# A change to a kernel

A Trainium2 kernel in Tile. Each change is traced through the code before it is run; then its result is given, and at the end why.

## The kernel

This version passes the check below.

~~~python
from contextlib import ExitStack
import concourse.bass as bass
import concourse.tile as tile
from concourse import mybir
from concourse.masks import make_identity
from concourse._compat import with_exitstack
F32 = mybir.dt.float32
U32 = mybir.dt.uint32
I32 = mybir.dt.int32
BF16 = mybir.dt.bfloat16
AF = mybir.ActivationFunctionType
ALU = mybir.AluOpType
AX = mybir.AxisListType
P = 128
CW = 512
RES = 6
TOPK = 4
BJ = 64
KC = 126
OOB = 4095
LN_EPS = 1e-5
DIST_EPS = 1e-10
DEG_EPS = 1e-6
@with_exitstack
def kernel_body(
    ctx: ExitStack,
    tc: tile.TileContext,
    x: bass.AP,
    adjT: bass.AP,
    w1: bass.AP,
    b1: bass.AP,
    w2: bass.AP,
    b2: bass.AP,
    w_att: bass.AP,
    a_att: bass.AP,
    w_lap_t: bass.AP,
    b_lap: bass.AP,
    w_cat_t: bass.AP,
    b_cat: bass.AP,
    out: bass.AP,
):
    nc = tc.nc
    N, D = x.shape
    assert D == P
    T = (N + P - 1) // P
    C = (N + CW - 1) // CW
    FULL = N // P
    LAST = N - FULL * P
    NQ = T
    S = T - RES
    NB = (N + BJ - 1) // BJ
    HALF = N // 2
    pw = [min(P, N - t * P) for t in range(T)]
    cw = [min(CW, N - c * CW) for c in range(C)]
    chunk_tiles = [range(c * 4, min(T, c * 4 + 4)) for c in range(C)]
    const = ctx.enter_context(tc.tile_pool(name="const", bufs=1))
    big = ctx.enter_context(tc.tile_pool(name="big", bufs=1))
    stream = ctx.enter_context(tc.tile_pool(name="stream", bufs=3))
    small = ctx.enter_context(tc.tile_pool(name="small", bufs=3))
    psum = ExitStack()
    acc_pool = psum.enter_context(tc.tile_pool(name="acc", bufs=6, space=bass.MemoryType.PSUM))
    mis_pool = psum.enter_context(tc.tile_pool(name="mis", bufs=2, space=bass.MemoryType.PSUM))
    dram = ctx.enter_context(tc.tile_pool(name="dram", bufs=1, space=bass.MemoryType.DRAM))
    def acc_tile():
        return acc_pool.tile([P, CW], F32, tag="acc", name="acc")
    def mis_tile():
        return mis_pool.tile([P, CW], F32, tag="mis", name="mis")
    def load_strip(rows):
        s = stream.tile([P, N], F32, tag="strip", name="strip")
        nc.sync.dma_start(s[: pw[rows], :], adjT[rows * P : rows * P + pw[rows], :])
        return s
    res = big.tile([P, RES, N], F32, tag="res", name="res")
    for i in range(S, T):
        nc.sync.dma_start(res[: pw[i], i - S, :], adjT[i * P : i * P + pw[i], :])
    xs = big.tile([P, T, D], F32, tag="xs", name="xs")
    if LAST:
        nc.gpsimd.memset(xs[:, FULL, :], 0.0)
        nc.scalar.dma_start(xs[:LAST, FULL, :], x[FULL * P :, :])
    nc.scalar.dma_start(xs[:, :FULL, :], x[: FULL * P, :].rearrange("(t p) d -> p t d", p=P))
    ident = const.tile([P, P], F32, tag="ident", name="ident")
    make_identity(nc, ident)
    ones = const.tile([P, 1], F32, tag="ones", name="ones")
    nc.vector.memset(ones, 1.0)
    def load_const(src, cols, name):
        t = const.tile([P, cols], F32, tag=name, name=name)
        nc.scalar.dma_start(t, src)
        return t
    def load_rows(src, cols, name):
        return load_const(bass.AP(tensor=src.tensor, offset=src.offset, ap=[[0, P], [1, cols]]), cols, name)
    w1_sb = load_const(w1, D, "w1")
    w2_sb = load_const(w2, D, "w2")
    wa_sb = load_const(w_att, D, "w_att")
    wl_sb = load_const(w_lap_t, D, "w_lap")
    wx_sb = load_const(w_cat_t[:D, :], D, "w_cat_x")
    wh_sb = load_const(w_cat_t[D:, :], D, "w_cat_h")
    b1_sb = load_rows(b1, D, "b1")
    b2_sb = load_rows(b2, D, "b2")
    bl_sb = load_rows(b_lap, D, "b_lap")
    bc_sb = load_rows(b_cat, D, "b_cat")
    a_sb = load_rows(a_att, 2 * D, "a_att")
    hT = big.tile([P, N], F32, tag="hT", name="hT")
    mv = const.tile([P, T, 2], F32, tag="mv", name="mv")
    nc.vector.memset(mv, 1.0)
    def evacuate(n, dst, src):
        if n % 2:
            nc.scalar.copy(dst, src)
        else:
            nc.vector.tensor_copy(dst, src)
    def adj_times(y, done, lead):
        lead = dict(lead)
        accs = [acc_tile() for _ in range(C)]
        def add(c, i, src, first, last):
            nc.tensor.matmul(
                accs[c][:, : cw[c]], lhsT=y[: pw[i], i, :], rhs=src[: pw[i], c * CW : c * CW + cw[c]],
                start=first, stop=last,
            )
        for n, i in enumerate(list(lead) + [i for i in range(S) if i not in lead]):
            src = lead[i] if i in lead else load_strip(i)
            for c in range(C):
                add(c, i, src, n == 0, False)
        for c in range(C):
            for i in range(S, T):
                add(c, i, res[:, i - S, :], False, i == T - 1)
            nc.scalar.copy(hT[:, c * CW : c * CW + cw[c]], accs[c][:, : cw[c]])
            done(c, chunk_tiles[c])
    def load_panel(g, c):
        s = stream.tile([P, 4, CW], F32, tag="strip", name="part")
        nc.sync.dma_start(
            s[:, :, : cw[c]],
            adjT[g * 4 * P : (g + 1) * 4 * P, c * CW : c * CW + cw[c]].rearrange("(t p) k -> p t k", p=P),
        )
        return s
    def by_panels(weights, done, tick=None):
        for c in range(C):
            w = cw[c]
            acc = acc_tile()
            for i in range(T):
                if i < S:
                    if i % 4 == 0:
                        part = load_panel(i // 4, c)
                    src = part[:, i % 4, :w]
                else:
                    src = res[: pw[i], i - S, c * CW : c * CW + w]
                lhsT = weights(i)
                nc.tensor.matmul(
                    acc[: lhsT.shape[-1], :w], lhsT=lhsT, rhs=src, start=(i == 0), stop=(i == T - 1 and tick is None)
                )
                if i == T - 1:
                    done(c, acc)
                if tick is not None:
                    tick()
    def into_hT(then):
        def done(c, acc):
            nc.scalar.copy(hT[:, c * CW : c * CW + cw[c]], acc[:, : cw[c]])
            then(c, chunk_tiles[c])
        return done
    def rows_of(y):
        return lambda i: y[: pw[i], i, :]
    def inv_sqrt(dst, src):
        nc.scalar.activation(dst, src, AF.Sqrt)
        nc.vector.reciprocal(dst, dst)
    def scale_rows(dst, src, s, ts):
        t0, t1 = ts[0], ts[-1] + 1
        nc.vector.tensor_mul(
            dst[:, t0:t1, :], src[:, t0:t1, :], s[:, t0:t1, None].to_broadcast([P, t1 - t0, D])
        )
    def add_bias(b):
        nc.vector.tensor_add(xs, xs, b[:, None, :].to_broadcast([P, T, D]))
    def normalize(ts, xs):
        t0, t1 = ts[0], ts[-1] + 1
        for t in ts:
            st = small.tile([P, 6], F32, tag="st", name="st")
            nc.vector.bn_stats(st[: pw[t]], xs[: pw[t], t, :])
            nc.vector.bn_aggr(mv[: pw[t], t, :], st[: pw[t]])
        rstd = small.tile([P, 4], F32, tag="rstd", name="rstd")
        nc.vector.tensor_scalar_add(rstd[:, : t1 - t0], mv[:, t0:t1, 1], LN_EPS)
        inv_sqrt(rstd[:, : t1 - t0], rstd[:, : t1 - t0])
        for t in ts:
            nc.vector.tensor_scalar(
                xs[: pw[t], t, :], xs[: pw[t], t, :], mv[: pw[t], t, 0:1], rstd[: pw[t], t - t0 : t - t0 + 1],
                op0=ALU.subtract, op1=ALU.mult,
            )
    def rows_from(dst, col, ts, exp_scale=None):
        ts = list(ts)
        for g in range(0, len(ts), 4):
            grp = ts[g : g + 4]
            ps = mis_tile()
            w = 0
            for t in grp:
                nc.tensor.transpose(
                    ps[:, w : w + pw[t]], col[: pw[t], t : t + 1].to_broadcast([pw[t], P]), ident[: pw[t], : pw[t]]
                )
                w += pw[t]
            if exp_scale is None:
                evacuate(g // 4, dst[:, g * P : g * P + w], ps[:, :w])
            else:
                nc.scalar.activation(dst[:, g * P : g * P + w], ps[:, :w], AF.Exp, scale=exp_scale)
    def linear(t, wgt):
        po = mis_tile()
        nc.tensor.matmul(po[: pw[t], :D], lhsT=hT[:, t * P : t * P + pw[t]], rhs=wgt, start=True, stop=True)
        return po
    deg = const.tile([P, T], F32, tag="deg", name="deg")
    nc.vector.memset(deg, 1.0)
    with tc.tile_pool(name="degp", bufs=1) as degp:
        colsum = degp.tile([P, N], F32, tag="colsum", name="colsum")
        nc.vector.tensor_add(colsum, res[:, 0, :], res[:, 1, :])
        held = {}
        for i in [*range(S + 2, T), *range(S)]:
            src = res[:, i - S, :] if i >= S else load_strip(i)
            if i < S:
                held[i] = src
            nc.vector.tensor_add(colsum[: pw[i]], colsum[: pw[i]], src[: pw[i], :])
        dps = mis_tile()
        for t in range(T):
            nc.tensor.matmul(
                dps[: pw[t], t : t + 1], lhsT=colsum[:, t * P : t * P + pw[t]], rhs=ones, start=True, stop=True
            )
        nc.vector.tensor_copy(deg[:, :FULL], dps[:, :FULL])
        if LAST:
            nc.vector.tensor_copy(deg[:LAST, FULL : FULL + 1], dps[:LAST, FULL : FULL + 1])
    dinv = const.tile([P, T], F32, tag="dinv", name="dinv")
    inv_sqrt(dinv, deg)
    y = big.tile([P, T, D], F32, tag="y", name="y")
    scale_rows(y, xs, dinv, range(T))
    d2inv = const.tile([P, T], F32, tag="d2inv", name="d2inv")
    att1 = ctx.enter_context(tc.tile_pool(name="att1", bufs=1))
    rr = att1.tile([P, T], F32, tag="rr", name="rr")
    cc = att1.tile([P, T], F32, tag="cc", name="cc")
    e_r = att1.tile([P, T], F32, tag="e_r", name="e_r")
    f_r = att1.tile([P, T], F32, tag="f_r", name="f_r")
    f_out = att1.tile([P, T], F32, tag="f_out", name="f_out")
    jidx = att1.tile([P, NQ], U32, tag="jidx", name="jidx")
    csort = att1.tile([P, NQ], F32, tag="csort", name="csort")
    g_col = att1.tile([P, NQ], F32, tag="g_col", name="g_col")
    g_inv = att1.tile([P, NQ], F32, tag="g_inv", name="g_inv")
    cnt_max = att1.tile([P, 1], F32, tag="cnt_max", name="cnt_max")
    flag = att1.tile([P, 1], I32, tag="flag", name="flag")
    slot_e = att1.tile([P, NB], F32, tag="slot_e", name="slot_e")
    slot_f = att1.tile([P, NB], F32, tag="slot_f", name="slot_f")
    slot_i = [att1.tile([P, NB], U32, tag=f"slot_i{h}", name=f"slot_i{h}") for h in range(2)]
    bw = [min(BJ, N - b * BJ) for b in range(NB)]
    def atile(shape, name, dt=F32):
        return att1.tile([P] + shape, dt, tag=name, name=name)
    iota_i = atile([P], "iota_i", I32)
    nc.gpsimd.iota(iota_i, pattern=[[1, P]], base=0, channel_multiplier=0)
    iota = atile([P], "iota")
    nc.vector.tensor_copy(iota, iota_i)
    node_i = atile([T], "node_i", I32)
    nc.gpsimd.iota(node_i, pattern=[[P, T]], base=0, channel_multiplier=1)
    node = atile([T], "node")
    nc.vector.tensor_copy(node, node_i)
    node_oob = atile([T], "node_oob")
    nc.vector.tensor_scalar_add(node_oob, node, -float(OOB))
    upper_b = atile([P], "upper_b", BF16)
    nc.gpsimd.memset(upper_b, 1.0)
    nc.gpsimd.affine_select(
        upper_b, upper_b, pattern=[[1, P]], compare_op=ALU.is_gt, fill=0.0, base=0, channel_multiplier=-1
    )
    lower = atile([P], "lower")
    nc.gpsimd.memset(lower, 1.0)
    nc.gpsimd.affine_select(
        lower, lower, pattern=[[-1, P]], compare_op=ALU.is_gt, fill=0.0, base=0, channel_multiplier=1
    )
    ones_b = atile([P], "ones_b", BF16)
    nc.vector.memset(ones_b, 1.0)
    ones_f = atile([P], "ones_f")
    nc.vector.memset(ones_f, 1.0)
    dead = atile([T], "dead")
    nc.vector.memset(dead, 0.0)
    if LAST:
        nc.vector.memset(dead[:, FULL : FULL + 1], 64.0)
        nc.vector.memset(dead[:LAST, FULL : FULL + 1], 0.0)
    after = atile([T], "after")
    for t in range(T):
        nc.gpsimd.memset(after[:, t : t + 1], float(N - t * P - pw[t]))
    edge = atile([NB], "edge")
    nc.vector.tensor_scalar_mul(edge, iota[:, :NB], float(BJ))
    wae = atile([D + 2], "wae")
    nc.vector.tensor_copy(wae[:, :D], wa_sb)
    for half in range(2):
        junk = small.tile([P, D], F32, tag="junk", name="junk")
        nc.vector.scalar_tensor_tensor(
            junk, wa_sb, 1.0, a_sb[:, half * D : (half + 1) * D],
            op0=ALU.mult, op1=ALU.mult, accum_out=wae[:, D + half : D + half + 1],
        )
    near_pool = ctx.enter_context(tc.tile_pool(name="near", bufs=1))
    near = near_pool.tile([P, T, 8], F32, tag="near", name="near")
    where = near_pool.tile([P, T, 8], U32, tag="where", name="where")
    sim = near_pool.tile([P, T, TOPK], F32, tag="sim", name="sim")
    y2_rows = dram.tile([N, D], F32, tag="y2_rows", name="y2_rows")
    with tc.tile_pool(name="knn", bufs=1) as knn:
        nsq = knn.tile([P, T], F32, tag="nsq", name="nsq")
        nsq3 = knn.tile([3, N], BF16, tag="nsq3", name="nsq3")
        ones3 = knn.tile([3, P], BF16, tag="ones3", name="ones3")
        nc.vector.memset(ones3, 1.0)
        zT = knn.tile([P, N], F32, tag="zT", name="zT")
        nc.vector.memset(nsq, 0.0)
        if LAST:
            nc.vector.memset(near[:, FULL, :], 0.0)
        def make_z(c, ts):
            t0, w = ts[0], len(ts)
            for t in ts:
                p = pw[t]
                po = linear(t, w1_sb)
                z = small.tile([P, D], F32, tag="z", name="z")
                nc.vector.scalar_tensor_tensor(
                    z[:p], po[:p, :D], dinv[:p, t : t + 1], b1_sb[:p], op0=ALU.mult, op1=ALU.add
                )
                nc.vector.scalar_tensor_tensor(z[:p], z[:p], 0.1, z[:p], op0=ALU.mult, op1=ALU.max)
                junk = small.tile([P, D], F32, tag="junk", name="junk")
                nc.vector.scalar_tensor_tensor(
                    junk[:p], z[:p], -1.0, z[:p], op0=ALU.mult, op1=ALU.mult, accum_out=nsq[:p, t : t + 1]
                )
                pt = mis_tile()
                nc.tensor.transpose(pt[:, :p], z[:p], ident[:p, :p])
                nc.scalar.copy(zT[:, t * P : t * P + p], pt[:, :p])
            parts = small.tile([P, 4, 3], F32, tag="parts", name="parts")
            rest = small.tile([P, 4], F32, tag="rest", name="rest")
            part_b = small.tile([P, 4], BF16, tag="part_b", name="part_b")
            nc.vector.tensor_copy(rest[:, :w], nsq[:, t0 : t0 + w])
            for n in range(3):
                nc.vector.tensor_copy(part_b[:, :w], rest[:, :w])
                nc.vector.tensor_copy(parts[:, :w, n], part_b[:, :w])
                if n < 2:
                    nc.vector.tensor_sub(rest[:, :w], rest[:, :w], parts[:, :w, n])
            ps = mis_tile()
            for t in ts:
                o = t * P - c * CW
                nc.tensor.transpose(ps[:3, o : o + pw[t]], parts[: pw[t], t - t0, :], ident[: pw[t], : pw[t]])
            nc.scalar.copy(nsq3[:, c * CW : c * CW + cw[c]], ps[:3, : cw[c]])
        adj_times(y, make_z, lead=[(i, held[i]) for i in range(S - 3, S)])
        y2 = big.tile([P, T, D], F32, tag="y", name="y2")
        def weigh(ts):
            t0, t1 = ts[0], ts[-1] + 1
            nr, sm = near[:, t0:t1, :TOPK], sim[:, t0:t1, :]
            nc.vector.tensor_add(nr, nr, nsq[:, t0:t1, None].to_broadcast([P, t1 - t0, TOPK]))
            nc.vector.tensor_scalar(nr, nr, 0.0, DIST_EPS, op0=ALU.min, op1=ALU.subtract)
            nc.scalar.activation(sm, nr, AF.Sqrt, scale=-1.0)
            nc.scalar.activation(sm, sm, AF.Exp, scale=-0.5)
            dd = d2inv[:, t0:t1]
            nc.vector.tensor_reduce(dd, sm, AX.X, ALU.add)
            nc.vector.tensor_add(dd, dd, deg[:, t0:t1])
            inv_sqrt(dd, dd)
            scale_rows(y2, xs, d2inv, ts)
            full = min(t1, FULL)
            nc.scalar.dma_start(
                y2_rows[t0 * P : full * P, :].rearrange("(t p) d -> p t d", p=P), y2[:, t0:full, :]
            )
            if full < t1:
                nc.scalar.dma_start(y2_rows[FULL * P :, :], y2[:LAST, FULL, :])
        with tc.tile_pool(name="keys", bufs=3) as keys:
            for t in range(T):
                p = pw[t]
                z2 = small.tile([P, P], F32, tag="z", name="z2")
                nc.scalar.mul(z2[:, :p], zT[:, t * P : t * P + p], 2.0)
                key = keys.tile([P, N], F32, tag="key", name="key")
                pks = [acc_tile() for _ in range(C)]
                for c in range(C):
                    cs = slice(c * CW, c * CW + cw[c])
                    nc.tensor.matmul(pks[c][:p, : cw[c]], lhsT=ones3[:, :p], rhs=nsq3[:, cs], start=True, stop=False)
                for c in range(C):
                    cs = slice(c * CW, c * CW + cw[c])
                    nc.tensor.matmul(pks[c][:p, : cw[c]], lhsT=z2[:, :p], rhs=zT[:, cs], start=False, stop=True)
                    nc.scalar.copy(key[:p, cs], pks[c][:p, : cw[c]])
                nc.vector.max(near[:p, t, :], key[:p])
                nc.vector.max_index(where[:p, t, :], near[:p, t, :], key[:p])
                if t == T - 6:
                    weigh(range(0, T - 5))
            weigh(range(T - 5, T))
    psum.close()
    acc_pool = psum.enter_context(tc.tile_pool(name="acc1", bufs=3, space=bass.MemoryType.PSUM))
    mis_pool = psum.enter_context(tc.tile_pool(name="mis1", bufs=4, space=bass.MemoryType.PSUM))
    rk_pool = psum.enter_context(tc.tile_pool(name="rk", bufs=1, space=bass.MemoryType.PSUM))
    wide = ctx.enter_context(tc.tile_pool(name="wide", bufs=1))
    xwe = wide.tile([P, T, D + 2], F32, tag="wide", name="xwe")
    late = ExitStack()
    got_pool = late.enter_context(tc.tile_pool(name="got", bufs=16))
    sum_pool = late.enter_context(tc.tile_pool(name="sum", bufs=1))
    near_sum = sum_pool.tile([P, T, D], F32, tag="near_sum", name="near_sum")
    def sum_near(t):
        p = pw[t]
        g = near_sum[:p, t, :]
        for k in range(TOPK):
            got = got_pool.tile([P, D], F32, tag="got", name="got")
            nc.gpsimd.indirect_dma_start(
                out=got[:p, :], out_offset=None, in_=y2_rows[:, :],
                in_offset=bass.IndirectOffsetOnAxis(ap=where[:p, t, k : k + 1], axis=0),
                bounds_check=N - 1, oob_is_err=False,
            )
            if k == 0:
                nc.vector.tensor_scalar_mul(g, got[:p], sim[:p, t, k : k + 1])
            else:
                nc.vector.scalar_tensor_tensor(
                    g, got[:p], sim[:p, t, k : k + 1], g, op0=ALU.mult, op1=ALU.add
                )
    def add_near(c, acc):
        ts = chunk_tiles[c]
        for t in ts:
            p = pw[t]
            o = t * P - c * CW
            nc.tensor.matmul(
                acc[:, o : o + p], lhsT=near_sum[:p, t, :], rhs=ident[:p, :p], start=False, stop=(t == ts[-1])
            )
    xw_rows = dram.tile([N, D], F32, tag="xw_rows", name="xw_rows")
    if LAST:
        nc.gpsimd.memset(xwe[:, FULL, :], 0.0)
    c_row = hT
    rows_m = atile([T], "rows_m")
    rows_d = atile([T], "rows_d")
    nc.vector.memset(rows_m, 0.0)
    add_bias(b2_sb)
    rk = rk_pool.tile([P, T], F32, tag="rk", name="rk")
    def norm0(ts):
        for t in ts:
            p = pw[t]
            po = linear(t, w2_sb)
            nc.vector.scalar_tensor_tensor(
                xs[:p, t, :], po[:p, :D], d2inv[:p, t : t + 1], xs[:p, t, :], op0=ALU.mult, op1=ALU.add
            )
        normalize(ts, xs)
    xTs, masks = {}, {}
    def turn(t):
        p = pw[t]
        pt = mis_tile()
        nc.tensor.transpose(pt[:, :p], xs[:p, t, :], ident[:p, :p])
        xTs[t] = small.tile([P, P], F32, tag="xT", name="xT")
        nc.scalar.copy(xTs[t][:, :p], pt[:, :p])
    def times_w(t):
        p = pw[t]
        po = mis_tile()
        nc.tensor.matmul(po[:p, : D + 2], lhsT=xTs[t][:, :p], rhs=wae, start=True, stop=True)
        nc.scalar.copy(xwe[:p, t, :], po[:p, : D + 2])
    def rank_rows(t):
        p, o = pw[t], t * P
        pc = mis_tile()
        nc.tensor.transpose(pc[:, :p], xwe[:p, t, D : D + 1].to_broadcast([p, P]), ident[:p, :p])
        nc.scalar.copy(c_row[:, o : o + p], pc[:, :p])
        s = xwe[:p, t, D : D + 1]
        if t:
            mask = masks[t] = sum_pool.tile([P, N], BF16, tag="mask", name="mask", bufs=3)
            nc.vector.tensor_scalar(mask[:p, :o], c_row[:p, :o], s, None, op0=ALU.is_ge)
            nc.scalar.activation(mask[:p, :o], mask[:p, :o], AF.Copy, accum_out=rows_m[:p, t : t + 1])
        eq = small.tile([P, P], F32, tag="junk", name="eq")
        nc.vector.scalar_tensor_tensor(
            eq[:p, :p], c_row[:p, o : o + p], s, lower[:p, :p], op0=ALU.is_equal, op1=ALU.mult
        )
        nc.vector.scalar_tensor_tensor(
            eq[:p, :p], c_row[:p, o : o + p], s, eq[:p, :p], op0=ALU.is_gt, op1=ALU.add,
            accum_out=rows_d[:p, t : t + 1],
        )
    def rank_columns(t):
        p = pw[t]
        for u in range(t):
            nc.tensor.matmul(
                rk[:, u : u + 1], lhsT=masks[t][:p, u * P : (u + 1) * P], rhs=ones_b[:p, :1],
                start=(t == 1 and u == 0), stop=(t == T - 1), skip_group_check=True,
            )
    due = []
    ticks = 0
    def at(n, f, *args):
        due.append((n, len(due), f, args))
    def run_due():
        while True:
            ready = [d for d in due if d[0] <= ticks]
            if not ready:
                return
            d = min(ready)
            due.remove(d)
            d[2](*d[3])
    def tick():
        nonlocal ticks
        ticks += 1
        run_due()
    for c in range(C):
        for k, t in enumerate(chunk_tiles[c]):
            at(T * c + 20 - 3 * c + (11 * k) // 2, sum_near, t)
    def end_pass2(c, acc):
        n = T * (c + 1) + (18 - 3 * c if c < C - 1 else 0)
        def finish():
            add_near(c, acc)
            nc.scalar.copy(hT[:, c * CW : c * CW + cw[c]], acc[:, : cw[c]])
        at(n, finish)
        at(n + 2, norm0, chunk_tiles[c])
        for k, t in enumerate(chunk_tiles[c]):
            at(n + 10 + 3 * k, turn, t)
            at(n + 12 + 3 * k, times_w, t)
            at(n + 14 + 3 * k, rank_rows, t)
            if t:
                at(n + 20 + 3 * k, rank_columns, t)
    with tc.manual_schedule(engines={nc.tensor.engine, nc.vector.engine, nc.scalar.engine}):
        by_panels(rows_of(y2), end_pass2, tick)
        while due:
            tick()
    late.close()
    lwx = ctx.enter_context(tc.tile_pool(name="lwx", bufs=1))
    xws = lwx.tile([P, NQ, D], F32, tag="xws", name="xws")
    lw = lwx.tile([P, NB, BJ], F32, tag="lw", name="lw")
    g_row = hT
    with tc.tile_pool(name="rank", bufs=1) as rank, tc.tile_pool(name="rank2", bufs=2) as rank2:
        def rtile(shape, name, dt=F32):
            return rank.tile([P] + shape, dt, tag=name, name=name)
        nc.scalar.dma_start(xw_rows[: FULL * P, :].rearrange("(t p) d -> p t d", p=P), xwe[:, :FULL, :D])
        if LAST:
            nc.scalar.dma_start(xw_rows[FULL * P :, :], xwe[:LAST, FULL, :D])
        nc.vector.tensor_copy(cc, xwe[:, :, D])
        nc.vector.tensor_copy(rr, xwe[:, :, D + 1])
        nc.scalar.activation(e_r, rr, AF.Exp)
        nc.scalar.activation(f_r, rr, AF.Exp, scale=0.01)
        rk_f = rtile([T], "rk_f")
        nc.vector.memset(rk_f, float(OOB))
        nc.vector.tensor_add(rows_m, rows_m, after)
        nc.vector.tensor_sub(rows_m[:, : T - 1], rows_m[:, : T - 1], rk[:, : T - 1])
        nc.vector.tensor_add(rk_f[:, : T - 1], rows_m[:, : T - 1], rows_d[:, : T - 1])
        lp = pw[T - 1]
        nc.vector.tensor_add(rk_f[:lp, T - 1 :], rows_m[:lp, T - 1 :], rows_d[:lp, T - 1 :])
        grid = [P, T, NB]
        tmp = rtile([T, NB], "tmp")
        nc.vector.tensor_tensor(
            tmp, rk_f[:, :, None].to_broadcast(grid), edge[:, None, :].to_broadcast(grid), op=ALU.is_equal
        )
        nc.vector.tensor_mul(tmp, tmp, cc[:, :, None].to_broadcast(grid))
        c_part = rtile([NB], "c_part")
        nc.vector.tensor_reduce(c_part, tmp.rearrange("p t b -> p b t"), AX.X, ALU.add)
        c_edge = mis_tile()
        nc.tensor.matmul(c_edge[:, :NB], lhsT=ones_f, rhs=c_part, start=True, stop=True)
        neg_r = rtile([T], "neg_r")
        nc.vector.tensor_scalar_mul(neg_r, rr, -1.0)
        nc.vector.tensor_tensor(
            tmp[:, :, 1:], c_edge[:, None, 1:NB].to_broadcast([P, T, NB - 1]),
            neg_r[:, :, None].to_broadcast([P, T, NB - 1]), op=ALU.is_ge,
        )
        blk = rtile([T], "blk")
        nc.vector.tensor_reduce(blk, tmp[:, :, 1:], AX.X, ALU.add)
        nc.vector.tensor_add(blk, blk, dead)
        blk_g, iota_g = blk[:, :, None].to_broadcast(grid), iota[:, None, :NB].to_broadcast(grid)
        lc = wide.tile([P, T, NB, 2], F32, tag="wide", name="lc")
        for side, (op, v) in enumerate(((ALU.is_gt, e_r), (ALU.is_lt, f_r))):
            nc.vector.tensor_tensor(tmp, blk_g, iota_g, op=op)
            nc.vector.tensor_mul(lc[:, :, :, side], tmp, v[:, :, None].to_broadcast(grid))
        nc.vector.scalar_tensor_tensor(f_out, deg, 0.0, f_r, op0=ALU.is_gt, op1=ALU.mult)
        nc.vector.tensor_scalar_mul(f_out, f_out, -1.0)
        in_b = rtile([T, NB], "in_b")
        nc.vector.tensor_tensor(in_b, blk_g, iota_g, op=ALU.is_equal)
        in_bb = rtile([T, NB], "in_bb", BF16)
        nc.vector.tensor_copy(in_bb, in_b)
        place = rtile([T, NB], "place")
        totals = rtile([T, NB], "totals")
        half_t = (T + 1) // 2
        for g in range(2):
            t0, t1 = g * half_t, min(T, (g + 1) * half_t)
            rhs = in_bb[:, t0:t1, :].rearrange("p t b -> p (t b)")
            for dst, lhs in ((totals, ones_b), (place, upper_b)):
                ps = mis_tile()
                nc.tensor.matmul(ps[:, : (t1 - t0) * NB], lhsT=lhs, rhs=rhs, start=True, stop=True)
                nc.scalar.copy(dst[:, t0:t1, :].rearrange("p t b -> p (t b)"), ps[:, : (t1 - t0) * NB])
        for t in range(1, T):
            nc.vector.tensor_add(totals[:, t, :], totals[:, t - 1, :], totals[:, t, :])
        nc.vector.reduce_max(cnt_max, totals[:, T - 1, :], AX.X)
        nc.vector.tensor_copy(flag, cnt_max)
        nc.vector.tensor_add(place[:, 1:, :], place[:, 1:, :], totals[:, : T - 1, :])
        nc.vector.tensor_mul(place, place, in_b)
        pos = rtile([T], "pos")
        nc.vector.tensor_reduce(pos, place, AX.X, ALU.add)
        val_b = big.tile([P, T, 3, NB], F32, tag="y", name="val_b")
        for n, v in enumerate((node_oob, e_r, f_r)):
            nc.vector.tensor_mul(val_b[:, :, n, :], in_b, v[:, :, None].to_broadcast(grid))
        sl = mis_tile()
        for t in range(T):
            at = rank2.tile([P, P], F32, tag="at", name="at")
            nc.vector.tensor_scalar(at, iota, pos[:, t : t + 1], None, op0=ALU.is_equal)
            nc.tensor.matmul(
                sl[:, : 3 * NB], lhsT=at, rhs=val_b[:, t, :, :].rearrange("p a b -> p (a b)"),
                start=(t == 0), stop=(t == T - 1),
            )
        for h in range(2):
            nc.vector.tensor_scalar(
                slot_i[h], sl[:, :NB], 2.0, 2.0 * OOB + h, op0=ALU.mult, op1=ALU.add
            )
        nc.vector.tensor_scalar_add(slot_e, sl[:, NB : 2 * NB], ident[:, KC : KC + 1])
        nc.vector.tensor_scalar_add(slot_f, sl[:, 2 * NB : 3 * NB], ident[:, KC + 1 : KC + 2])
        rk_i = rtile([T], "rk_i", I32)
        nc.vector.tensor_copy(rk_i, rk_f)
        hi_i = rtile([T], "hi_i", I32)
        nc.vector.tensor_single_scalar(hi_i, rk_i, 7, op=ALU.arith_shift_right)
        hi = rtile([T], "hi")
        nc.vector.tensor_copy(hi, hi_i)
        lo = rtile([T], "lo")
        nc.vector.scalar_tensor_tensor(lo, hi, -float(P), rk_f, op0=ALU.mult, op1=ALU.add)
        of_q = rtile([T, NQ], "of_q")
        nc.vector.tensor_tensor(
            of_q, hi[:, :, None].to_broadcast([P, T, NQ]), iota[:, None, :NQ].to_broadcast([P, T, NQ]),
            op=ALU.is_equal,
        )
        val_q = big.tile([P, T, 2, NQ], F32, tag="y", name="val_q")
        nc.vector.tensor_mul(val_q[:, :, 0, :], of_q, node[:, :, None].to_broadcast([P, T, NQ]))
        nc.vector.tensor_mul(val_q[:, :, 1, :], of_q, cc[:, :, None].to_broadcast([P, T, NQ]))
        js = mis_tile()
        for t in range(T):
            at = rank2.tile([P, P], F32, tag="at", name="at")
            nc.vector.tensor_scalar(at, iota, lo[:, t : t + 1], None, op0=ALU.is_equal)
            nc.tensor.matmul(
                js[:, : 2 * NQ], lhsT=at, rhs=val_q[:, t, :, :].rearrange("p a q -> p (a q)"),
                start=(t == 0), stop=(t == T - 1),
            )
        nc.vector.tensor_copy(jidx, js[:, :NQ])
        nc.vector.tensor_copy(csort, js[:, NQ : 2 * NQ])
        nc.scalar.activation(g_col, csort, AF.Exp, scale=0.99)
        nc.scalar.activation(g_inv, csort, AF.Exp, scale=-0.99)
        for q in range(NQ):
            p = pw[q]
            nc.gpsimd.indirect_dma_start(
                out=xws[:p, q, :], out_offset=None, in_=xw_rows[:, :],
                in_offset=bass.IndirectOffsetOnAxis(ap=jidx[:p, q : q + 1], axis=0),
                bounds_check=N - 1, oob_is_err=False,
            )
            nc.scalar.mul(xws[:p, q, :], xws[:p, q, :], g_col[:p, q : q + 1])
        rows_from(g_row, csort, range(T), 0.99)
        for b in range(NB):
            nc.vector.tensor_scalar(
                lw[:, b, : bw[b]], g_row[:, b * BJ : b * BJ + bw[b]], slot_e[:, b : b + 1], slot_f[:, b : b + 1],
                op0=ALU.mult, op1=ALU.max,
            )
    gb = hT
    rows_from(gb, rr, range(T), 0.99)
    carry = big.tile([P, N], F32, tag="y", name="carry")
    def mix(w, q, num, col, haccs, pool):
        p = pw[q]
        inv = pool.tile([P, w], F32, tag=f"inv{w}", name="inv")
        nc.scalar.activation(inv[:p], num[:p, :w], AF.Ln)
        nc.scalar.activation(inv[:p], inv[:p], AF.Exp, scale=-1.0)
        err = pool.tile([P, w], F32, tag=f"err{w}", name="err")
        nc.vector.tensor_mul(err[:p], inv[:p], num[:p, :w])
        nc.vector.scalar_tensor_tensor(err[:p], err[:p], 2.0, inv[:p], op0=ALU.subtract, op1=ALU.mult)
        nc.vector.scalar_tensor_tensor(
            err[:p], gb[:p, col : col + w], g_inv[:p, q : q + 1], err[:p], op0=ALU.max, op1=ALU.mult
        )
        for o in range(0, w, CW):
            e = min(w, o + CW)
            nc.tensor.matmul(
                haccs[:, o:e], lhsT=xws[:p, q, :], rhs=err[:p, o:e], start=(q == 0), stop=(q == NQ - 1)
            )
    def end_carry(c, acc):
        evacuate(c, carry[: 2 * NB, c * CW : c * CW + cw[c]], acc[: 2 * NB, : cw[c]])
    by_panels(lambda i: lc[: pw[i], i, :, :].rearrange("p b s -> p (b s)"), end_carry)
    psum.close()
    adj_half = adjT.rearrange("n (h k) -> (n h) k", h=2)
    WIDE = 2 * CW
    NARROW = HALF - WIDE
    assert 0 < NARROW <= CW
    mT = wide.tile([P, N], F32, tag="wide", name="mT")
    over = nc.values_load(flag[0:1, 0:1], min_val=0, max_val=N)
    with tc.If(over > KC) as full:
        with (
            tc.tile_pool(name="dense", bufs=1) as dense,
            tc.tile_pool(name="dps", bufs=1, space=bass.MemoryType.PSUM) as dps,
        ):
            nc.scalar.preload_act_table_set("natural_log_exp_and_others")
            for t in range(T):
                ps = dps.tile([P, 3 * CW], F32, tag="num", name="ps")
                nc.tensor.transpose(
                    ps[:, : pw[t]], csort[: pw[t], t : t + 1].to_broadcast([pw[t], P]), ident[: pw[t], : pw[t]]
                )
                nc.scalar.activation(carry[:, t * P : t * P + pw[t]], ps[:, : pw[t]], AF.Exp, scale=0.99)
            for h in range(2):
                hacc = dps.tile([P, 3 * CW], F32, tag="hacc", name="hacc")
                for q in range(NQ):
                    num = dps.tile([P, 3 * CW], F32, tag="num", name="num")
                    for i in range(T):
                        wts = dense.tile([P, P], F32, tag="wts", name="wts", bufs=2)
                        nc.vector.tensor_scalar(
                            wts[: pw[i], : pw[q]], carry[: pw[i], q * P : q * P + pw[q]],
                            e_r[: pw[i], i : i + 1], f_r[: pw[i], i : i + 1], op0=ALU.mult, op1=ALU.max,
                        )
                        s = stream.tile([P, HALF], F32, tag="strip", name="part")
                        nc.sync.dma_start(s[: pw[i]], adjT[i * P : i * P + pw[i], h * HALF : (h + 1) * HALF])
                        for c0 in range(0, HALF, CW):
                            c1 = min(HALF, c0 + CW)
                            nc.tensor.matmul(
                                num[: pw[q], c0:c1], lhsT=wts[: pw[i], : pw[q]], rhs=s[: pw[i], c0:c1],
                                start=(i == 0), stop=(i == T - 1),
                            )
                    mix(HALF, q, num, h * HALF, hacc, dense)
                nc.scalar.copy(mT[:, h * HALF : (h + 1) * HALF], hacc[:, :HALF])
    with full.Else():
        with (
            tc.tile_pool(name="own", bufs=2) as own,
            tc.tile_pool(name="ops", bufs=1, space=bass.MemoryType.PSUM) as ops,
        ):
            nc.scalar.preload_act_table_set("natural_log_exp_and_others")
            for h in range(2):
                hacc = ops.tile([P, 3 * CW], F32, tag="hacc", name="hacc")
                for q in range(NQ):
                    pair = [b for b in (2 * q, 2 * q + 1) if b < NB]
                    rows = stream.tile([P, 2, HALF], F32, tag="strip", name="rows")
                    for n, b in enumerate(pair):
                        nc.gpsimd.indirect_dma_start(
                            out=rows[:KC, n, :], out_offset=None, in_=adj_half[:, :],
                            in_offset=bass.IndirectOffsetOnAxis(ap=slot_i[h][:KC, b : b + 1], axis=0),
                            bounds_check=2 * N - 1, oob_is_err=False,
                        )
                        nc.sync.dma_start(
                            rows[KC : KC + 2, n, :], carry[2 * b : 2 * b + 2, h * HALF : (h + 1) * HALF]
                        )
                    for c0, w, bufs in ((0, WIDE, 2), (WIDE, NARROW, 1)):
                        num = ops.tile([P, w], F32, tag=f"num{w}", name="num", bufs=bufs)
                        for o in range(0, w, CW):
                            e = min(w, o + CW)
                            for n, b in enumerate(pair):
                                nc.tensor.matmul(
                                    num[n * BJ : n * BJ + bw[b], o:e], lhsT=lw[:, b, : bw[b]],
                                    rhs=rows[:, n, c0 + o : c0 + e], start=True, stop=True,
                                )
                        mix(w, q, num, h * HALF + c0, hacc[:, c0 : c0 + w], own)
                nc.scalar.copy(mT[:, h * HALF : (h + 1) * HALF], hacc[:, :HALF])
    acc_pool = ctx.enter_context(tc.tile_pool(name="acc2", bufs=3, space=bass.MemoryType.PSUM))
    mis_pool = ctx.enter_context(tc.tile_pool(name="mis2", bufs=5, space=bass.MemoryType.PSUM))
    mixed = big.tile([P, T, D], F32, tag="y", name="mixed")
    for t in range(T):
        p = pw[t]
        pt = mis_tile()
        nc.tensor.transpose(pt[:p, :D], mT[:, t * P : t * P + p], ident)
        nc.vector.tensor_scalar_mul(mixed[:p, t, :], pt[:p, :D], f_out[:p, t : t + 1])
    nc.vector.tensor_scalar_add(dinv, deg, DEG_EPS)
    inv_sqrt(dinv, dinv)
    y3 = wide.tile([P, T, D], F32, tag="wide", name="y3")
    def end_layer1(c, ts):
        for t in ts:
            p = pw[t]
            pt = mis_tile()
            nc.tensor.transpose(pt[:p, :D], hT[:, t * P : t * P + p], ident)
            nc.vector.tensor_add(xs[:p, t, :], xs[:p, t, :], pt[:p, :D])
        normalize(ts, xs)
        for t in ts:
            nc.scalar.mul(y3[: pw[t], t, :], xs[: pw[t], t, :], dinv[: pw[t], t : t + 1])
            nc.gpsimd.tensor_add(xs[: pw[t], t, :], xs[: pw[t], t, :], bl_sb[: pw[t]])
    by_panels(rows_of(mixed), into_hT(end_layer1))
    own3 = big.tile([P, T, D], F32, tag="y", name="own3")
    def end_layer2(c, ts):
        for t in ts:
            p = pw[t]
            po = linear(t, wl_sb)
            nc.vector.scalar_tensor_tensor(
                xs[:p, t, :], po[:p, :D], dinv[:p, t : t + 1], xs[:p, t, :], op0=ALU.mult, op1=ALU.add
            )
        normalize(ts, xs)
    by_panels(rows_of(y3), into_hT(end_layer2))
    for t in range(T):
        p = pw[t]
        pt = mis_tile()
        nc.tensor.transpose(pt[:, :p], xs[:p, t, :], ident[:p, :p])
        xT = small.tile([P, P], F32, tag="xT", name="xT")
        nc.scalar.copy(xT[:, :p], pt[:, :p])
        po = mis_tile()
        nc.tensor.matmul(po[:p, :D], lhsT=xT[:, :p], rhs=wx_sb, start=True, stop=True)
        nc.vector.tensor_add(own3[:p, t, :], po[:p, :D], bc_sb[:p])
    last = wide.tile([P, T, D], F32, tag="wide", name="last")
    def end_layer3(c, ts):
        for t in ts:
            p = pw[t]
            po = linear(t, wh_sb)
            nc.vector.tensor_add(own3[:p, t, :], po[:p, :D], own3[:p, t, :])
            nc.vector.scalar_tensor_tensor(
                last[:p, t, :], own3[:p, t, :], 0.0, xs[:p, t, :], op0=ALU.max, op1=ALU.add
            )
        normalize(ts, last)
        t0, t1 = ts[0], min(ts[-1] + 1, FULL)
        nc.sync.dma_start(out[t0 * P : t1 * P, :].rearrange("(t p) d -> p t d", p=P), last[:, t0:t1, :])
        if t1 <= ts[-1]:
            nc.sync.dma_start(out[FULL * P :, :], last[:LAST, FULL, :])
    by_panels(rows_of(xs), into_hT(end_layer3))
def kernel(**inputs):
    import numpy as np
    import concourse.bacc as bacc
    from concourse.bass_utils import run_bass_kernel_spmd
    ins = [
        ("x", inputs["x"]),
        ("adjT", np.asarray(inputs["adj"]).T),
        ("w1", inputs["L0_gnn_W1"]),
        ("b1", inputs["L0_gnn_b1"]),
        ("w2", inputs["L0_gnn_W2"]),
        ("b2", inputs["L0_gnn_b2"]),
        ("w_att", inputs["L1_gnn_W"]),
        ("a_att", inputs["L1_gnn_a"]),
        ("w_lap_t", np.asarray(inputs["L2_gnn_W"]).T),
        ("b_lap", inputs["L2_gnn_b"]),
        ("w_cat_t", np.asarray(inputs["L3_gnn_W"]).T),
        ("b_cat", inputs["L3_gnn_b"]),
    ]
    nc = bacc.Bacc("TRN2", target_bir_lowering=False, num_devices=1)
    arrays, args = {}, []
    for name, a in ins:
        a = np.ascontiguousarray(a)
        arrays[f"in_{name}"] = a
        args.append(nc.dram_tensor(f"in_{name}", a.shape, mybir.dt.from_np(a.dtype), kind="ExternalInput").ap())
    shape = arrays["in_x"].shape
    args.append(nc.dram_tensor("out_0", shape, F32, kind="ExternalOutput").ap())
    with tile.TileContext(nc) as tc:
        kernel_body(tc, *args)
    r = run_bass_kernel_spmd(nc, [arrays], core_ids=[0])
    return r.results[0]["out_0"]
~~~

## The check

Each version is built for the chip and then run in the instruction-level simulator with its race detector on. The run must end, and the outputs must be finite and agree with the reference within bounds. A version can fail by a data race, a semaphore race, a deadlock, NaN or inf, wrong values, a read of memory that it has not written, or a refusal by the build. The simulator fills memory that was never written with NaN and refuses most reads of bytes that still belong to an earlier tile. Tile gives a tile its slot at its first write; tiles of one tag take their slots in the order in which the code first writes them, while other ready work may be reordered; a deadlock over slots is found when the kernel is built.

## Change 1, to the kernel above

~~~diff
--- before.py
+++ after.py
@@ -21,6 +21,20 @@
 LN_EPS = 1e-5
 DIST_EPS = 1e-10
 DEG_EPS = 1e-6
+class Due:
+    def __init__(self):
+        self.n, self.work = 0, []
+    def at(self, n, f, *args):
+        self.work.append((n, len(self.work), f, args))
+        self.work.sort(key=lambda w: w[:2])
+    def tick(self):
+        self.n += 1
+        while self.work and self.work[0][0] <= self.n:
+            _, _, f, args = self.work.pop(0)
+            f(*args)
+    def flush(self):
+        while self.work:
+            self.tick()
 @with_exitstack
 def kernel_body(
     ctx: ExitStack,
@@ -65,13 +79,9 @@
         return acc_pool.tile([P, CW], F32, tag="acc", name="acc")
     def mis_tile():
         return mis_pool.tile([P, CW], F32, tag="mis", name="mis")
-    def load_strip(rows):
-        s = stream.tile([P, N], F32, tag="strip", name="strip")
-        nc.sync.dma_start(s[: pw[rows], :], adjT[rows * P : rows * P + pw[rows], :])
-        return s
     res = big.tile([P, RES, N], F32, tag="res", name="res")
-    for i in range(S, T):
-        nc.sync.dma_start(res[: pw[i], i - S, :], adjT[i * P : i * P + pw[i], :])
+    if LAST:
+        nc.gpsimd.memset(res[:, RES - 1, :], 0.0)
     xs = big.tile([P, T, D], F32, tag="xs", name="xs")
     if LAST:
         nc.gpsimd.memset(xs[:, FULL, :], 0.0)
@@ -106,25 +116,8 @@
             nc.scalar.copy(dst, src)
         else:
             nc.vector.tensor_copy(dst, src)
-    def adj_times(y, done, lead):
-        lead = dict(lead)
-        accs = [acc_tile() for _ in range(C)]
-        def add(c, i, src, first, last):
-            nc.tensor.matmul(
-                accs[c][:, : cw[c]], lhsT=y[: pw[i], i, :], rhs=src[: pw[i], c * CW : c * CW + cw[c]],
-                start=first, stop=last,
-            )
-        for n, i in enumerate(list(lead) + [i for i in range(S) if i not in lead]):
-            src = lead[i] if i in lead else load_strip(i)
-            for c in range(C):
-                add(c, i, src, n == 0, False)
-        for c in range(C):
-            for i in range(S, T):
-                add(c, i, res[:, i - S, :], False, i == T - 1)
-            nc.scalar.copy(hT[:, c * CW : c * CW + cw[c]], accs[c][:, : cw[c]])
-            done(c, chunk_tiles[c])
-    def load_panel(g, c):
-        s = stream.tile([P, 4, CW], F32, tag="strip", name="part")
+    def load_panel(g, c, pool=stream):
+        s = pool.tile([P, 4, CW], F32, tag="strip", name="part")
         nc.sync.dma_start(
             s[:, :, : cw[c]],
             adjT[g * 4 * P : (g + 1) * 4 * P, c * CW : c * CW + cw[c]].rearrange("(t p) k -> p t k", p=P),
@@ -201,27 +194,8 @@
         return po
     deg = const.tile([P, T], F32, tag="deg", name="deg")
     nc.vector.memset(deg, 1.0)
-    with tc.tile_pool(name="degp", bufs=1) as degp:
-        colsum = degp.tile([P, N], F32, tag="colsum", name="colsum")
-        nc.vector.tensor_add(colsum, res[:, 0, :], res[:, 1, :])
-        held = {}
-        for i in [*range(S + 2, T), *range(S)]:
-            src = res[:, i - S, :] if i >= S else load_strip(i)
-            if i < S:
-                held[i] = src
-            nc.vector.tensor_add(colsum[: pw[i]], colsum[: pw[i]], src[: pw[i], :])
-        dps = mis_tile()
-        for t in range(T):
-            nc.tensor.matmul(
-                dps[: pw[t], t : t + 1], lhsT=colsum[:, t * P : t * P + pw[t]], rhs=ones, start=True, stop=True
-            )
-        nc.vector.tensor_copy(deg[:, :FULL], dps[:, :FULL])
-        if LAST:
-            nc.vector.tensor_copy(deg[:LAST, FULL : FULL + 1], dps[:LAST, FULL : FULL + 1])
     dinv = const.tile([P, T], F32, tag="dinv", name="dinv")
-    inv_sqrt(dinv, deg)
     y = big.tile([P, T, D], F32, tag="y", name="y")
-    scale_rows(y, xs, dinv, range(T))
     d2inv = const.tile([P, T], F32, tag="d2inv", name="d2inv")
     att1 = ctx.enter_context(tc.tile_pool(name="att1", bufs=1))
     rr = att1.tile([P, T], F32, tag="rr", name="rr")
@@ -297,12 +271,12 @@
         nc.vector.memset(nsq, 0.0)
         if LAST:
             nc.vector.memset(near[:, FULL, :], 0.0)
-        def make_z(c, ts):
-            t0, w = ts[0], len(ts)
+        zs = {}
+        def make_z(ts):
             for t in ts:
                 p = pw[t]
                 po = linear(t, w1_sb)
-                z = small.tile([P, D], F32, tag="z", name="z")
+                z = zs[t] = knn.tile([P, D], F32, tag="z", name="z", bufs=4)
                 nc.vector.scalar_tensor_tensor(
                     z[:p], po[:p, :D], dinv[:p, t : t + 1], b1_sb[:p], op0=ALU.mult, op1=ALU.add
                 )
@@ -311,9 +285,13 @@
                 nc.vector.scalar_tensor_tensor(
                     junk[:p], z[:p], -1.0, z[:p], op0=ALU.mult, op1=ALU.mult, accum_out=nsq[:p, t : t + 1]
                 )
-                pt = mis_tile()
-                nc.tensor.transpose(pt[:, :p], z[:p], ident[:p, :p])
-                nc.scalar.copy(zT[:, t * P : t * P + p], pt[:, :p])
+        def turn_z(t):
+            p = pw[t]
+            pt = mis_tile()
+            nc.tensor.transpose(pt[:, :p], zs[t][:p], ident[:p, :p])
+            nc.scalar.copy(zT[:, t * P : t * P + p], pt[:, :p])
+        def split_norms(c, ts):
+            t0, w = ts[0], len(ts)
             parts = small.tile([P, 4, 3], F32, tag="parts", name="parts")
             rest = small.tile([P, 4], F32, tag="rest", name="rest")
             part_b = small.tile([P, 4], BF16, tag="part_b", name="part_b")
@@ -323,12 +301,89 @@
                 nc.vector.tensor_copy(parts[:, :w, n], part_b[:, :w])
                 if n < 2:
                     nc.vector.tensor_sub(rest[:, :w], rest[:, :w], parts[:, :w, n])
+            return parts
+        def turn_norms(c, ts, parts):
             ps = mis_tile()
             for t in ts:
                 o = t * P - c * CW
-                nc.tensor.transpose(ps[:3, o : o + pw[t]], parts[: pw[t], t - t0, :], ident[: pw[t], : pw[t]])
+                nc.tensor.transpose(ps[:3, o : o + pw[t]], parts[: pw[t], t - ts[0], :], ident[: pw[t], : pw[t]])
             nc.scalar.copy(nsq3[:, c * CW : c * CW + cw[c]], ps[:3, : cw[c]])
-        adj_times(y, make_z, lead=[(i, held[i]) for i in range(S - 3, S)])
+        accs = [acc_tile() for _ in range(C)]
+        def add(c, i, src, first=False, last=False):
+            nc.tensor.matmul(
+                accs[c][:, : cw[c]], lhsT=y[: pw[i], i, :], rhs=src[: pw[i], : cw[c]], start=first, stop=last
+            )
+        def resident(c, i):
+            return res[:, i - S, c * CW : c * CW + cw[c]]
+        due = Due()
+        def add_group(c, g, part, last=False):
+            for i in chunk_tiles[g]:
+                add(c, i, part[:, i % 4, :] if i < S else resident(c, i), i == 0, last and i == chunk_tiles[g][-1])
+                due.tick()
+        def finish(c):
+            ts = chunk_tiles[c]
+            nc.scalar.copy(hT[:, c * CW : c * CW + cw[c]], accs[c][:, : cw[c]])
+            due.at(due.n + 2, make_z, ts)
+            for k, t in enumerate(ts):
+                due.at(due.n + 7 + k, turn_z, t)
+            def norms():
+                parts = split_norms(c, ts)
+                due.at(due.n + 5, turn_norms, c, ts, parts)
+            due.at(due.n + 7, norms)
+        G = S // 4
+        with (
+            tc.tile_pool(name="load", bufs=4) as load,
+            tc.tile_pool(name="degp", bufs=2) as degp,
+            tc.manual_schedule(engines={nc.tensor.engine}),
+        ):
+            wait = None
+            for c in range(C):
+                w = cw[c]
+                parts = [load_panel(g, c, load if g < G - 1 else stream) for g in range(G)]
+                nc.sync.dma_start(
+                    res[:, : FULL - S, c * CW : c * CW + w],
+                    adjT[S * P : FULL * P, c * CW : c * CW + w].rearrange("(t p) k -> p t k", p=P),
+                )
+                if LAST:
+                    nc.sync.dma_start(res[:LAST, FULL - S, c * CW : c * CW + w], adjT[FULL * P :, c * CW : c * CW + w])
+                both = degp.tile([P, 2, CW], F32, tag="both", name="both")
+                nc.vector.tensor_add(both[:, :, :w], parts[0][:, :2, :w], parts[0][:, 2:, :w])
+                more = [part[:, n : n + 2, :w] for part in parts[1:] for n in (0, 2)]
+                more += [res[:, n : n + 2, c * CW : c * CW + w] for n in range(0, RES, 2)]
+                for m in more:
+                    nc.vector.tensor_add(both[:, :, :w], both[:, :, :w], m)
+                for g in range(min(c, G)):
+                    add_group(c, g, parts[g])
+                    if wait is not None:
+                        add_group(*wait)
+                        wait = None
+                if c == C - 1:
+                    add_group(c, G, None)
+                ts = chunk_tiles[c]
+                dps = mis_tile()
+                for k, t in enumerate(ts):
+                    for n in range(2):
+                        nc.tensor.matmul(
+                            dps[: pw[t], k : k + 1], lhsT=both[:, n, k * P : k * P + pw[t]], rhs=ones,
+                            start=(n == 0), stop=(n == 1),
+                        )
+                full = sum(pw[t] == P for t in ts)
+                t0, t1 = ts[0], ts[-1] + 1
+                nc.vector.tensor_copy(deg[:, t0 : t0 + full], dps[:, :full])
+                if t0 + full < t1:
+                    nc.vector.tensor_copy(deg[:LAST, t0 + full : t1], dps[:LAST, full : full + 1])
+                inv_sqrt(dinv[:, t0:t1], deg[:, t0:t1])
+                scale_rows(y, xs, dinv, ts)
+                wait = (c, c, parts[c] if c < G else None, c == C - 1)
+            for c in range(C - 1):
+                for g in range(c + 1, C):
+                    if g == C - 1 and wait is not None:
+                        add_group(*wait)
+                        wait = None
+                        finish(C - 1)
+                    add_group(c, g, load_panel(g, c) if g < G else None, g == C - 1)
+                finish(c)
+            due.flush()
         y2 = big.tile([P, T, D], F32, tag="y", name="y2")
         def weigh(ts):
             t0, t1 = ts[0], ts[-1] + 1
@@ -355,10 +410,15 @@
                 nc.scalar.mul(z2[:, :p], zT[:, t * P : t * P + p], 2.0)
                 key = keys.tile([P, N], F32, tag="key", name="key")
                 pks = [acc_tile() for _ in range(C)]
-                for c in range(C):
+                def norms(c):
                     cs = slice(c * CW, c * CW + cw[c])
                     nc.tensor.matmul(pks[c][:p, : cw[c]], lhsT=ones3[:, :p], rhs=nsq3[:, cs], start=True, stop=False)
-                for c in range(C):
+                if t:
+                    for c in range(C):
+                        norms(c)
+                for c in range(C) if t else [C - 1, *range(C - 1)]:
+                    if not t:
+                        norms(c)
                     cs = slice(c * CW, c * CW + cw[c])
                     nc.tensor.matmul(pks[c][:p, : cw[c]], lhsT=z2[:, :p], rhs=zT[:, cs], start=False, stop=True)
                     nc.scalar.copy(key[:p, cs], pks[c][:p, : cw[c]])
@@ -455,22 +515,8 @@
                 rk[:, u : u + 1], lhsT=masks[t][:p, u * P : (u + 1) * P], rhs=ones_b[:p, :1],
                 start=(t == 1 and u == 0), stop=(t == T - 1), skip_group_check=True,
             )
-    due = []
-    ticks = 0
-    def at(n, f, *args):
-        due.append((n, len(due), f, args))
-    def run_due():
-        while True:
-            ready = [d for d in due if d[0] <= ticks]
-            if not ready:
-                return
-            d = min(ready)
-            due.remove(d)
-            d[2](*d[3])
-    def tick():
-        nonlocal ticks
-        ticks += 1
-        run_due()
+    due = Due()
+    at = due.at
     for c in range(C):
         for k, t in enumerate(chunk_tiles[c]):
             at(T * c + 20 - 3 * c + (11 * k) // 2, sum_near, t)
@@ -488,9 +534,8 @@
             if t:
                 at(n + 20 + 3 * k, rank_columns, t)
     with tc.manual_schedule(engines={nc.tensor.engine, nc.vector.engine, nc.scalar.engine}):
-        by_panels(rows_of(y2), end_pass2, tick)
-        while due:
-            tick()
+        by_panels(rows_of(y2), end_pass2, due.tick)
+        due.flush()
     late.close()
     lwx = ctx.enter_context(tc.tile_pool(name="lwx", bufs=1))
     xws = lwx.tile([P, NQ, D], F32, tag="xws", name="xws")
~~~

### Trace

1. The hunks, in order.
- `class Due`: a Python list of `(n, len, f, args)`, with `at`, `tick` and `flush`.
- `load_strip` and the whole-row DMAs into `res` go. `res[:, RES - 1, :]` gets a GpSimd memset.
- `adj_times` goes. `load_panel` takes a `pool`.
- The `degp` block goes, with the first `inv_sqrt(dinv, deg)` and `scale_rows(y, ...)`.
- `make_z` is split into `make_z`, `turn_z`, `split_norms` and `turn_norms`. `z` moves from `small` (3 slots) to `knn`, tag "z", `bufs=4`.
- A new chunk loop inside pools `load` (4) and `degp` (2), with TensorE under `manual_schedule`.
- The first `keys` tile orders its chunks last first.
- The second pass uses `Due` in place of `due`/`tick`.

2. Sizes. N is not printed. `0 < NARROW <= CW` gives 2048 < N <= 3072, so T lies in 17..24. `load_panel` reads whole groups of four tiles below S = T-6, and six `acc` slots hold C accumulators. T = 22 (S = 16, G = 4, C = 6) fits, and N near 2708 gives LAST = 20. T = 18 gives C = 5. In both cases the last chunk has two tiles: 20 and 21, or 16 and 17. T = 22 is used below.

3. Who writes `res` now? The chunk loop writes `res[:, : FULL - S, ...]` (indices 0..4) and `res[:LAST, FULL - S, ...]` (index 5) per chunk, and the memset zeroes the other partitions of index 5. Each column block is written before `both` reads it. The pairs `res[:, n : n + 2]`, n = 0, 2, 4, cover all six.

4. Degrees. `both` holds parts 0..3 and the residents folded into two halves, and two matmuls (n = 0 start, n = 1 stop) add them. Column k+1's start clears bits only after column k's pair has finished, so finished data stays. In the last chunk, full = 1 and `deg[:LAST, 21:22]` takes `dps[:20, 1:2]`. `dinv` and `y` are made per chunk before their use: `wait` delays group (c, c) until after the next chunk's first group. This closes.

5. Is every (c, g) accumulated once?
- c = 0: (0,0) through `wait` in trip 1, then g = 1..5.
- c = 2: g = 0, 1 in its own trip, (2,2) through `wait`, then 3..5.
- c = 5: g = 0..3, then `add_group(c, G, None)`, then (5,5) through `wait`.

Each starts with tile 0 (`i == 0`) and stops at tile 21. Six accumulators in six `acc` slots: complete.

6. `load` slots. Trip 0 fills three. Trip 1 needs three more while part (0,0) is kept for `wait`. Parts 1 and 2 of trip 0 free after the VectorE adds. Under strict rotation, trip 1's second part would wait for (0,0), whose release needs only (1,0) from slot 3. In trip 3, the parts replaced have had their matmuls in trip 2. No cycle here.

7. Space, per partition, padded to 32 bytes: const 7168, big 98464, stream 32544, small 5184, att1 5664, near 1760, knn 18688 with z at 4 x 512. That is 169472. `load` adds 32768 and `degp` 8192, giving 210432. The Trainium skill's SBUF page leaves about 208 KiB = 212992 after the descriptor scratch. The earlier code's `own` phase, by the same sum, is about 209952. It fits with about 2,400 bytes to spare, so a refusal is possible only if a reserve is hidden.

8. The due work, by hand. `finish(C - 1)` runs at c = 0, g = 5, before `add_group(0, 5, ...)`. Call the tick count n0.
- `make_z` of 20, 21 is due at n0+2, `turn_z(20)` at n0+7, `turn_z(21)` at n0+8, norms at n0+7.
- `add_group(0, 5)` has two tiles, so two ticks: at n0+2 `make_z` runs and writes z20 and z21.
- `finish(0)` then runs at n0+2: `make_z` of 0..3 is due at n0+4, `turn_z(0)` at n0+9.
- c = 1, g = 2 ticks n0+3..n0+6. At n0+4 `make_z(0..3)` is emitted. Only in g = 3, at n0+7, does `turn_z(20)` follow.

9. Do the z slots hold out? In order: z20, z21, z0, z1 fill all four slots of `bufs=4`. The fifth, z2, needs z20's slot. z20's last reader is the transpose in `turn_z(20)`: `nc.tensor.transpose(pt[:, :p], zs[t][:p], ident[:p, :p])`. It is emitted later, which alone would be only a delay: the VectorE write of z2 would wait for it.

10. Can that transpose run? It needs `pt = mis_tile()`, and the `mis` pool has `bufs=2`. First writes of tag "mis" in code order: po20, po21, po0, po1, po2, po3, then pt20. po0 and po1 are freed once z0 and z1 are written. po2 and po3 then take both slots, and each is freed only by its reader `nc.vector.scalar_tensor_tensor(z[:p], po[:p, :D], ...)`, which writes z2 and z3. So:
- pt20 waits for po2's or po3's release;
- po2's release waits for z2's first write, and po3's for z3's;
- z2 waits for z20's slot, z3 for z21's slot;
- z20 is freed only by the transpose into pt20, z21 by a later transpose.

The cycle is closed. z0 and z1 cannot help, since their `turn_z` comes at n0+9 and n0+10 and also needs `mis`.

11. Could reordering break it? TensorE is under `manual_schedule(engines={nc.tensor.engine})`, so its order is the code's. Without that, tiles of one tag are still first written in code order, so pt20 cannot overtake po2 and po3. Reordering VectorE frees nothing, because po2 has one reader only. In the passing code `make_z` transposed each z before the next tile's `linear`, so the two pools never held each other.

12. Remaining places. `Due.at` may repeat the second key after pops, but the stable sort by `w[:2]` keeps a usable order. In the `keys` loop at t = 0 each bank gets its start matmul just before its stop matmul. `norms` there is called in its own trip. In the second pass a different tie order would at most shift equal-tick work.

13. Weighing. Data and accumulation check out, and space is close but fits the sum. The cycle between the four z slots and the two `mis` banks holds on every schedule, so the forecast is a deadlock over slots, found when the kernel is built.

Verdict before the run: it deadlocks (chance of passing: 6 in 100).

### Result

The version deadlocked.

~~~text
DeadlockException: Deadlock detected!
Tile z_565 (needed by I-566, InstTensorScalarPtr from kernel.py::280) is waiting for a slot of tag 'z' (without tag= or offset=, a tile's tag is its name) of pool 'knn' (bufs=4); all of that tag's slots are held by z_532, z_539, z_551, z_558.
Tile mis_582 (needed by I-583, InstMatmult from kernel.py::291) is waiting for a slot of tag 'mis' (without tag= or offset=, a tile's tag is its name) of pool 'mis' (bufs=2); all of that tag's slots are held by mis_563, mis_570.
Tile part_1605 (needed by I-1606, InstDMACopy from kernel.py::121) is waiting for a slot of tag 'strip' of pool 'stream' (bufs=3); all of that tag's slots are held by part_1599, part_579, part_644.
If the tiles on a line above must be live at the same time, raise bufs= for their tag or give some of them another tag.
  line 842, in kernel: with tile.TileContext(nc) as tc:
~~~

## Trying a fix

Steps 9 and 10 name it: z_565 is z2, mis_582 is pt20, behind mis_563 and mis_570. Chunks 3 and 4 overlap too, so six slots would not suffice. A chunk's `make_z` must follow the previous chunk's last `turn_z`; `finish` sets both times.

~~~diff
--- before.py
+++ after.py
@@ -321,14 +321,17 @@
                 add(c, i, part[:, i % 4, :] if i < S else resident(c, i), i == 0, last and i == chunk_tiles[g][-1])
                 due.tick()
+        base = [0]
         def finish(c):
+            n = max(due.n, base[0])
+            base[0] = n + 9
             ts = chunk_tiles[c]
             nc.scalar.copy(hT[:, c * CW : c * CW + cw[c]], accs[c][:, : cw[c]])
-            due.at(due.n + 2, make_z, ts)
+            due.at(n + 2, make_z, ts)
             for k, t in enumerate(ts):
-                due.at(due.n + 7 + k, turn_z, t)
+                due.at(n + 7 + k, turn_z, t)
             def norms():
                 parts = split_norms(c, ts)
                 due.at(due.n + 5, turn_norms, c, ts, parts)
-            due.at(due.n + 7, norms)
+            due.at(n + 7, norms)
         G = S // 4
         with (
~~~

The last turn of a chunk comes at n + 10 and the next `make_z` at n + 11 or later, so at most four z tiles await a transpose and each reused slot has its reader emitted before. The `parts` tiles stay within three slots, and no bytes are added. `flush` runs longer but ends. The remaining risk is a second fault behind the build's stop. Chance of passing: 88 in 100.

The patched version produced NaN or inf.

~~~text
NonfiniteError: rows_11020 has 25410 nan elements, 38.7725830078125%
~~~

### A second try, on top of the first

The first fault is gone: the build finished, and a fault it hid now shows. A gather with `oob_is_err=False` skips rows whose index is out of range, so `rows` keeps its slot's old bytes there, and `lhsT` gives them weight 0. NaN times 0 is NaN. `load_strip` had written all N columns of each "strip" slot; the change removed it, and panels write only 4 x 512 = 2048. With N = 2708, HALF is 1354, so the read with n = 1 and c0 + o = 512 covers slot columns 1866 to 2377, 330 of them past 2047. The message fits: 25410 = 330 x 77 partitions, and 38.77 percent of 128 x 512. A repair can make the tails of all three slots finite; once suffices, since later writes are finite. The two adds keep all three tiles live together, so no slot is missed.

~~~diff
--- before.py
+++ after.py
@@ -83,4 +83,9 @@
     if LAST:
         nc.gpsimd.memset(res[:, RES - 1, :], 0.0)
+    tails = [stream.tile([P, N], F32, tag="strip", name="tail")[:, 4 * CW :] for _ in range(3)]
+    for s in tails:
+        nc.vector.memset(s, 0.0)
+    nc.vector.tensor_add(tails[1], tails[1], tails[2])
+    nc.vector.tensor_add(tails[0], tails[0], tails[1])
     xs = big.tile([P, T, D], F32, tag="xs", name="xs")
     if LAST:
~~~

The second add needs the first, and the first needs the third memset, so no slot is released before all three tails hold zeros. Panels fill columns 0 to 2047, and `rows` adds only finite data. The slots already have N columns, so space is unchanged, and the three tiles fit `bufs=3`. Risks left are a numeric fault behind the NaN or an objection to tiles written only in part. Chance of passing: 88 in 100.

The patched version passed the check.

The run confirms that the chained times in `finish` end the cycle and the zeroed tails end the NaN; it was not run on a chip. The patch cures both faults, with more order than needed: the first try's "must follow" is too strong, since by the count eight z slots would fit and break the cycle too. It gives up the overlap of one chunk's `make_z` with the previous chunk's turns. No run tested the tail lines without the chained times.

## Why change 1 failed

The first rule comes from the statement of the check: a tile gets its slot at its first write, in code order within a tag. It gives the slot up only after its last access, here by its last reader. A backlog that fills one tag closes a cycle when that reader needs a slot of another tag, and all the slots of that other tag are held by tiles whose own readers wait for a slot of the first. The old `make_z` transposed each z before the next `linear`, so no backlog could form.

The second rule concerns bytes that a bounds-checked gather leaves alone. They keep what the slot held before, and a zero weight hides them only if they are finite. Before the change, whole-row strips had filled the slots over the full width that `rows` reads. The panels stop short of it.

On a chip. The build stops while the instructions are being ordered, so no program exists and nothing reaches a chip.

The trace in hindsight. The forecast was right, and by the true cause. Steps 8 to 10 decided it. The same backlog would have come back later, where chunks 3 and 4 follow each other closely, which the trace did not reach.

Step 6 is false in "the parts replaced have had their matmuls in trip 2". Under strict rotation, trip 3's three loads replace groups 0 and 1 of chunk 2 and group 2 of chunk 1. The last feeds no matmul in trip 2, because trip 2 adds (2,0), (1,1) and (2,1); its readers are the VectorE adds. No cycle follows there.

Step 7's doubt about a hidden reserve is settled: the patched version leaves the sum at 210432 and builds. Its figure of 209952 for the earlier `own` phase is too high by 3680. `lc`, `[P, T, NB, 2]` in F32, takes 22 x 43 x 2 x 4 = 7568 bytes, so `xwe` sets the `wide` slot at 11456 and the sum is 206272; taking `lc` at twice its size gives the printed figure. The verdict does not rest on it.

The trace named no second fault, and step 13's "Data and accumulation check out" goes too far. The run after the first try showed NaN in `rows`. Step 1 had listed the removal of `load_strip`, but no step asked who else relied on what it left in the slots.

To carry over. When a loop body is split into deferred stages, count, at every point of the order, the tiles of each tag that one stage has made and the next stage has not yet used, across all queued chunks. Check whether freeing a slot of one tag needs a slot of another tag that the earlier stage has already filled. When a load that filled whole slots is removed, look for later tiles of that tag that are read where they were not written.
